# A change to a kernel

A Trainium2 kernel in raw Bass. Each change is traced through the code before it is run; then its result is given, and at the end why.

## The inputs

From the reference program:

~~~python
kernel_name = 'mk_sandwich_d4_jaxref_r8_13de20'
~~~

The reference program's inputs, by name, type and shape:

~~~text
L0_attn_x: float32 [8, 256, 128]
L0_attn_A_log: float32 [128]
L0_attn_B_w: float32 [128, 128]
L0_attn_B_b: float32 [128]
L0_attn_C_w: float32 [128, 128]
L0_attn_C_b: float32 [128]
L0_attn_norm_g: float32 [128]
L0_attn_norm_b: float32 [128]
L0_attn_ff1_w: float32 [64, 192]
L0_attn_ff1_b: float32 [64]
L0_attn_ff2_w: float32 [64, 192]
L0_attn_ff2_b: float32 [64]
L0_attn_ta_w: float32 [64, 192]
L0_attn_ta_b: float32 [64]
L0_attn_tb_w: float32 [64, 192]
L0_attn_tb_b: float32 [64]
L0_attn_out_w: float32 [128, 64]
L0_attn_out_b: float32 [128]
L0_ffn_w_freq_real: float32 [128, 128]
L0_ffn_w_freq_imag: float32 [128, 128]
L0_ffn_bias: float32 [128]
L1_attn_W_in: float32 [128, 128]
L1_attn_W_out: float32 [128, 128]
L1_attn_A_log: float32 [128, 16]
L1_attn_B_ssm: float32 [128, 16]
L1_attn_C_ssm: float32 [128, 16]
L1_attn_dt_log: float32 [128]
L1_attn_D_ssm: float32 [128]
L1_ffn_Wr: float32 [128, 8]
L1_ffn_br: float32 [8]
L1_ffn_W1: float32 [8, 128, 512]
L1_ffn_b1: float32 [8, 512]
L1_ffn_W2: float32 [8, 512, 128]
L1_ffn_b2: float32 [8, 128]
L2_attn_Wq: float32 [128, 128]
L2_attn_Wk: float32 [128, 128]
L2_attn_Wv: float32 [128, 128]
L2_attn_Wo: float32 [128, 128]
L2_attn_delta: float32 [128]
L2_attn_G1: float32 [128, 64]
L2_attn_G2: float32 [64, 128]
L2_attn_norm_w: float32 [128]
L2_ffn_W_lin: float32 [128, 128]
L2_ffn_b_lin: float32 [128]
L2_ffn_gate_w: float32 [8, 128]
L2_ffn_left: float32 [8, 128, 4]
L2_ffn_right: float32 [8, 4, 128]
L3_attn_W_in: float32 [128, 772]
L3_attn_conv_w: float32 [4, 512]
L3_attn_conv_b: float32 [512]
L3_attn_dt_bias: float32 [4]
L3_attn_A_log: float32 [4]
L3_attn_D: float32 [4]
L3_attn_norm_w: float32 [256]
L3_attn_W_out: float32 [256, 128]
L3_ffn_W_base: float32 [128, 128]
L3_ffn_b_base: float32 [128]
L3_ffn_Wd1: float32 [8, 128, 32]
L3_ffn_bd1: float32 [8, 32]
L3_ffn_Wd2: float32 [8, 32, 128]
L3_ffn_bd2: float32 [8, 128]
L3_ffn_Wa_down: float32 [8, 128, 64]
L3_ffn_ba_down: float32 [8, 64]
L3_ffn_Wa_up: float32 [8, 64, 128]
L3_ffn_ba_up: float32 [8, 128]
~~~

## The kernel

This version passes the check below. Parts that the changes do not touch are left out, as marked.

~~~python
from contextlib import ExitStack
import numpy as np
import concourse.bass as bass
from concourse import mybir
ALU = mybir.AluOpType
ACT = mybir.ActivationFunctionType
AX = mybir.AxisListType
F32 = mybir.dt.float32
I32 = mybir.dt.int32
U32 = mybir.dt.uint32
ds = bass.ds
P = 128
B, S, D = 8, 256, 128
TOK = B * S
# ... lines 15 to 19 left out
E = 8
# ... lines 21 to 23 left out
CAP = -(-12 * TOK // (10 * E))
# ... lines 25 to 27 left out
GATE_BITS = 30
FULL = [
# ... lines 30 to 34 left out
    ("same_expert", 128), ("earlier_tile", 128), ("iota8", E),
# ... lines 36 to 51 left out
class Seen:
    def __init__(self, eng, sem, per, turn=0):
        self.eng, self.sem, self.per, self.turn, self.k = eng, sem, per, turn, 0
    def wait(self, n=1):
        self.k += n
        self.eng.wait_ge(self.sem, self.turn * self.per + self.k)
    def again(self):
        self.eng.wait_ge(self.sem, self.turn * self.per + self.k)
    def step(self, ins):
        ins.then_inc(self.sem, 1)
        self.wait()
    def end(self):
        assert self.k == self.per, (self.sem, self.k, self.per)
class Stage(Seen):
    def wait(self, n=1):
        yield
        super().wait(n)
    def step(self, ins):
        ins.then_inc(self.sem, 1)
        yield from self.wait()
# ... lines 72 to 77 left out
class Memory:
    def __init__(self, nc, ctx):
        def sb(name, *shape, dt=F32):
            return ctx.enter_context(nc.sbuf_tensor(name, [P, *shape], dt))
# ... lines 82 to 95 left out
    def first_half(self, nc, ctx):
        def sb(name, *shape, dt=F32):
            return ctx.enter_context(nc.sbuf_tensor(name, [P, *shape], dt))
# ... lines 99 to 113 left out
        self.gatesT = sb("gates_by_expert", P)
    def W(self, name, rows=P):
        a, n = self.full_at[name]
        return self.full[0:rows, a:a + n]
# ... lines 118 to 129 left out
def setup(nc, m, x_in, full_in, rows_in, spread_in):
    with ExitStack() as ctx:
        ctx.callback(nc.all_engine_barrier)
        banks = psum_banks(nc, ctx, "setup_bank", 3)
# ... lines 134 to 136 left out
        early, late, exp_ready, arg_ready, step, halves, halves_copied, freq_sum = sems(
            nc, ctx, "early_params", "late_params", "exp_ready", "exp_argument_ready", "setup_step",
            "dft_halves", "dft_halves_copied", "freq_sum")
# ... lines 140 to 143 left out
        def _(sp):
# ... lines 145 to 148 left out
            sp.dma_start(m.spread[:, :], spread_in.broadcast_to([P, spread_in.shape[1]])).then_inc(late, 16)
        @block.scalar
        def _(act):
            arg = Seen(act, arg_ready, 0)
# ... lines 153 to 181 left out
        def _(dve):
            v = nc.vector
            s = Seen(dve, step, 0)
            e = Seen(dve, exp_ready, 0)
# ... lines 186 to 235 left out
def mean_var(v, s, st, w, src):
    for j in range(GT):
        last = v.bn_stats(st[:, j, :], src(j))
    yield from s.step(last)
# ... lines 240 to 243 left out
    yield from s.step(v.scalar_tensor_tensor(out=w[:, 3, :], in0=w[:, 3, :], scalar=0.25, in1=w[:, 3, :],
                                  op0=ALU.mult, op1=ALU.mult))
    yield from s.step(v.scalar_tensor_tensor(out=w[:, 1, :], in0=w[:, 4, :], scalar=1.0 / D, in1=w[:, 3, :],
                                  op0=ALU.mult, op1=ALU.add))
    return v.tensor_scalar(w[:, 2, :], w[:, 1, :], EPS, None, ALU.add)
def l0_states(nc, m):
    with ExitStack() as ctx:
# ... lines 251 to 260 left out
        def _(pool):
# ... lines 262 to 268 left out
            with pool.Fori(0, TURNS) as turn:
                by_turns(lambda n: part(turn, n))
        @block.vector
        def _(dve):
            v = nc.vector
            def part(turn, n):
# ... lines 275 to 285 left out
                for j in range(GT):
                    last = v.tensor_scalar(m.u[:, ds(g * GT + j, 1), :], m.x[:, ds(g * GT + j, 1), :],
                                           nrm[:, 0, j:j + 1], nrm[:, 5, j:j + 1], ALU.subtract, ALU.mult)
                yield from s.step(last)
                yield from rstd.wait()
                for j in range(GT):
                    last = v.tensor_scalar(xn[:, j, :], m.u[:, ds(g * GT + j, 1), :], nrm[:, 7, j:j + 1], None, ALU.mult)
                last.then_inc(xn_ready, 1)
# ... lines 294 to 297 left out
                for b in range(NB):
                    c = slice(b * S, (b + 1) * S)
                    last = v.scalar_tensor_tensor(out=bd[:, c], in0=banks[1][:, c], scalar=m.W("Bb"), in1=m.ainv[:, :],
                                                  op0=ALU.add, op1=ALU.mult)
                yield from s.step(last)
                for b in range(NB):
                    c = slice(b * S, (b + 1) * S)
                    last = v.tensor_tensor_scan(cs[:, c], m.W("ones")[:, 0:1].broadcast_to([P, S]), bd[:, c], 0.0,
                                                ALU.mult, ALU.add)
                yield from s.step(last)
                for b in range(NB):
                    c = slice(b * S, (b + 1) * S)
                    last = v.tensor_tensor(
                        m.states[:, :].rearrange("p (t b) -> p b t", b=B)[:, ds(g * NB + b, 1), :],
                        cs[:, c], m.apow[:, :], ALU.mult)
                yield from s.step(last)
                s.end()
            with dve.Fori(0, TURNS) as turn:
                by_turns(lambda n: part(turn, n))
        @block.tensor
        def _(pe):
            def part(turn, n):
                banks, (st, nrm, xn, xnT, bd, cs), (_, _, _, xn_ready, xnT_ps, xnT_ready, ball_ps) = streams[n]
                yield from Stage(pe, xn_ready, 1, turn).wait()
                for j in range(GT):
                    last = nc.tensor.transpose(banks[0][:, j * P:(j + 1) * P], xn[:, j, :], m.W("ident"))
                last.then_inc(xnT_ps, 1)
                yield from Stage(pe, xnT_ready, 1, turn).wait()
                nc.tensor.matmul(banks[1][:, :], m.W("BwT"), xnT[:, :], start=True, stop=True).then_inc(ball_ps, 1)
            with pe.Fori(0, TURNS) as turn:
                by_turns(lambda n: part(turn, n))
def l0_cell(nc, m):
    BT = 512 // (2 * B)
    PAIRS = S // (2 * BT)
    WARM, WARM_N = 5, 256
    with ExitStack() as ctx:
        ctx.callback(nc.all_engine_barrier)
        banks = psum_banks(nc, ctx, "cell_bank", 4)
# ... lines 336 to 345 left out
        def _(pe):
# ... lines 347 to 353 left out
            def fill(bank, x):
                sums = banks[bank][:, :].rearrange("p (t g b) -> p g t b", g=2, b=B)
                for g, (w, bias) in enumerate(((m.W("ffX"), m.row("ff_b")), (m.gateX[:, :], m.gate_b[0:1, :]))):
                    nc.tensor.matmul(sums[:, g], bias, m.row("one")[:, 0:BT * B], start=(g == 0), stop=False,
                                     skip_group_check=True)
                    nc.tensor.matmul(sums[:, g], w, x, start=False, stop=True, skip_group_check=True)
            fill(0, ssm[:, 0:BT * B])
            with pe.Fori(0, PAIRS) as turn:
                for k in range(2 * BT):
# ... lines 363 to 369 left out
                    nc.tensor.matmul(bank[:, c:c + B], m.ffH[:, :], h, start=False, stop=True, skip_group_check=True)
                    nc.tensor.matmul(bank[:, c + B:c + 2 * B], m.gateH[:, :], h, start=False, stop=True,
                                     skip_group_check=True).then_inc(sums_ready, 1)
# ... lines 373 to 378 left out
        def _(act):
# ... lines 380 to 383 left out
            with act.Fori(0, PAIRS) as turn:
# ... lines 385 to 390 left out
        def _(dve):
            v = nc.vector
            v.memset(ring[:, 0, :], 0.0).then_inc(mixed_ready, 1)
            with dve.Fori(0, PAIRS) as turn:
# ... lines 395 to 399 left out
                last = turn * (2 * BT + 1) + 2 * BT + 1
                dve.wait_ge(mixed_ready, last)
# ... lines 402 to 405 left out
class Norms:
    def __init__(self, nc, ctx, tag, per):
        sb = lambda name, *shape: ctx.enter_context(nc.sbuf_tensor(f"{tag}_{name}", [P, *shape], F32))
# ... lines 409 to 419 left out
    def scale(self, s, rstd, src, out):
# ... lines 421 to 424 left out
        for j in range(GT):
            last = v.tensor_scalar(out[:, j, :], src(j), self.w[:, 0, j:j + 1], self.w[:, 5, j:j + 1],
                                   ALU.subtract, ALU.mult)
        return last
    def add(self, s, rstd, src, out=None):
# ... lines 430 to 441 left out
def over(ap, n):
    return ap.unsqueeze(len(ap.shape)).broadcast_to([*ap.shape, n])
def transposed(nc, bank, src, ident):
    for j in range(GT):
        last = nc.tensor.transpose(bank[:, j * P:(j + 1) * P], src[:, j, :], ident)
    return last
def rows_out(nc, bank, bias, pairs):
    nc.tensor.matmul(bank[:, :].rearrange("p (j d) -> p j d", j=GT), bias[0], bias[1].unsqueeze(1).broadcast_to([1, GT, D]),
                     start=True, stop=False, skip_group_check=True)
    for j in range(GT):
        for n, (xT, w) in enumerate(pairs):
            last = nc.tensor.matmul(bank[:, j * P:(j + 1) * P], xT[:, j * P:(j + 1) * P], w, start=False, stop=True,
                                    skip_group_check=True)
    return last
def top2(v, s, p, k, iota, picked):
    K = k.shape
    mx, cand, one, rest = k[:, 0, :, 0:1], k[:, 1], k[:, 2], k[:, 3]
    src = p
    for n in range(2):
        yield from s.step(v.tensor_reduce(k[:, 0, :, 0], src, AX.X, ALU.max))
        yield from s.step(v.tensor_tensor(cand, src, over(k[:, 0, :, 0], E), ALU.is_lt))
        yield from s.step(v.scalar_tensor_tensor(out=cand, in0=cand, scalar=float(E), in1=iota, op0=ALU.mult, op1=ALU.add))
        yield from s.step(v.tensor_reduce(k[:, 0, :, 1], cand, AX.X, ALU.min))
        yield from s.step(v.tensor_tensor(k[:, 2 + 2 * n], cand, over(k[:, 0, :, 1], E), ALU.is_equal))
# ... lines 466 to 476 left out
def run_streams(nc, phase, **others):
    with ExitStack() as ctx:
# ... lines 479 to 481 left out
        def program(name):
            def _(eng):
                for prologue in [s[name + "_first"] for s in streams if name + "_first" in s]:
                    prologue(eng)
                with eng.Fori(0, TURNS) as turn:
# ... lines 487 to 496 left out
def l0_to_router(nc, m):
    def stream(ctx, n):
        banks = psum_banks(nc, ctx, f"mid_bank{n}_", 4)
        sb = lambda name, *shape: ctx.enter_context(nc.sbuf_tensor(f"{name}{n}", [P, *shape], F32))
# ... lines 501 to 520 left out
                nc.scalar.activation(xT[:, :], banks[1][:, :], ACT.Copy).then_inc(xT_ready, 1)
                if i == 1:
                    yield from Stage(act, xin_ps, 1, turn).wait()
                    nc.scalar.activation(xin[:, :], banks[2][:, :], ACT.Copy).then_inc(xin_ready, 1)
                    yield from Stage(act, ssm_ps, 1, turn).wait()
                    nc.scalar.activation(ssmT[:, :], banks[3][:, :], ACT.Copy).then_inc(ssm_ready, 1)
            nc.scalar.activation(m.xm[:, ds(g * GC, GC)], banks[1][:, :], ACT.Copy)
            yield from Stage(act, exp_arg, 1, turn).wait()
            nc.scalar.activation(k8[:, 7], k8[:, 6], ACT.Exp).then_inc(exp_ready, 1)
        def tensor(pe, turn):
            g = turn * STREAMS + n
            one = m.row("one")[:, 0:P]
            xn, xt = Stage(pe, norms.xn_ready, 3, turn), Stage(pe, xT_ready, 3, turn)
            yield from Stage(pe, cell_ready, 1, turn).wait()
            rows_out(nc, banks[0], (one, m.row("out_b")), [(cellT, m.outW[:, :])]).then_inc(rows_ready, 1)
            yield from xn.wait()
            transposed(nc, banks[1], norms.xn, m.W("ident")).then_inc(xT_ps, 1)
            yield from xt.wait()
            rows_out(nc, banks[0], (one, m.row("f_bias")), [(xT, m.freq[:, :])]).then_inc(rows_ready, 1)
            yield from xn.wait()
            transposed(nc, banks[1], norms.xn, m.W("ident")).then_inc(xT_ps, 1)
            yield from xt.wait()
            nc.tensor.matmul(banks[2][:, :], m.W("WinT"), xT[:, :], start=True, stop=True).then_inc(xin_ps, 1)
            yield from Stage(pe, xin_ready, 1, turn).wait()
            nc.tensor.matmul(banks[3][:, :], m.diag[:, NS, :], xin[:, :], start=True, stop=False)
            sc = Stage(pe, scanned, NS, turn)
            for i in range(NS):
                yield from sc.wait()
                ins = nc.tensor.matmul(banks[3][:, :], m.diag[:, i, :], states[:, i % 4, :], start=False,
                                       stop=(i == NS - 1))
                ins.then_inc(scan_used if i < NS - 1 else ssm_ps, 1)
            yield from Stage(pe, ssm_ready, 1, turn).wait()
            for j in range(GT):
                ins = nc.tensor.matmul(banks[0][:, j * P:(j + 1) * P], ssmT[:, j * P:(j + 1) * P], m.W("WoutT"),
                                       start=True, stop=True)
            ins.then_inc(rows_ready, 1)
            yield from xn.wait()
            transposed(nc, banks[1], norms.xn, m.W("ident")).then_inc(xT_ps, 1)
            yield from xt.wait()
            nc.tensor.matmul(banks[2][:, 0:GT * E].rearrange("p (j e) -> p j e", j=GT), one,
                             m.row("br").unsqueeze(1).broadcast_to([1, GT, E]), start=True, stop=False,
                             skip_group_check=True)
            for j in range(GT):
                ins = nc.tensor.matmul(banks[2][:, j * E:(j + 1) * E], xT[:, j * P:(j + 1) * P], m.W("Wr"),
                                       start=False, stop=True, skip_group_check=True)
            ins.then_inc(logits_ready, 1)
        def vector(dve, turn):
            g = turn * STREAMS + n
            v = nc.vector
            s, rows = Stage(dve, step, 51, turn), Stage(dve, rows_ready, 3, turn)
            rstd, used = Stage(dve, norms.rstd_ready, 6, turn), Stage(dve, scan_used, NS - 1, turn)
            group = m.x[:, ds(g * GT, GT), :]
            yield from s.step(v.tensor_copy(norms.x[:, :, :], group))
            yield from rows.wait()
            yield from s.step(v.tensor_tensor(norms.xn[:, :, :], banks[0][:, :].rearrange("p (j d) -> p j d", j=GT),
                                   m.u[:, ds(g * GT, GT), :], ALU.add))
            yield from norms.add(s, rstd, lambda j: norms.xn[:, j, :])
            yield from norms.normed(s, rstd)
            yield from rows.wait()
            yield from norms.add(s, rstd, tiles_of(banks[0]))
            yield from norms.normed(s, rstd)
            yield from Stage(dve, xin_ready, 1, turn).wait()
            for i in range(NS):
                if i >= 4:
                    yield from used.wait()
                v.tensor_tensor_scan(states[:, i % 4, :], m.abar[:, i, :], xin[:, :], 0.0, ALU.mult, ALU.add)\
                    .then_inc(scanned, 1)
            yield from rows.wait()
            yield from norms.add(s, rstd, tiles_of(banks[0]))
            yield from norms.normed(s, rstd)
            yield from Stage(dve, logits_ready, 1, turn).wait()
            yield from softmax8(v, s, None, banks[2][:, 0:GT * E].rearrange("p (j e) -> p j e", j=GT), k8, exp_arg,
                     Stage(dve, exp_ready, 1, turn))
            yield from top2(v, s, k8[:, 5], k8, m.W("iota8").unsqueeze(1).broadcast_to([P, GT, E]), picked[:, :, :])
            yield from s.step(v.tensor_tensor(k8[:, 1], k8[:, 5], picked[:, :, :], ALU.mult))
            yield from s.step(v.tensor_scalar(picked[:, :, :], picked[:, :, :], -1.0, None, ALU.add))
            v.tensor_tensor(m.gates[:, :, :].rearrange("p e j -> p j e")[:, ds(g * GT, GT), :],
                            picked[:, :, :], k8[:, 1], ALU.add)
            yield from s.step(v.tensor_copy(group, norms.x[:, :, :]))
            s.end()
# ... lines 601 to 613 stand in the diff
        @block.tensor
# ... lines 615 to 660 stand in the diff
            dve.wait_ge(back, 1)
            s.step(v.tensor_copy(m.gates[:, :, :].rearrange("p e j -> p (e j)"), banks[2][:, 0:P]))
def experts(nc, m, w1_in, b1_in, w2_in, b2_in):
    PAIRS, QUARTERS, HT = E // 2, TOK // 512, HID // P
    with ExitStack() as ctx:
        ctx.callback(nc.all_engine_barrier)
        banks = psum_banks(nc, ctx, "moe_bank", 8)
        sb = lambda name, *shape: ctx.enter_context(nc.sbuf_tensor(name, [P, *shape], F32))
        w1, w2, b1 = sb("w1", 2, HID), sb("w2", 2, HT, D), sb("b1", 2, HT)
        hid, gate, b2, gT = sb("hidden", 2, HT, 512), sb("pair_gates", 2, TILES), sb("b2", D), sb("gates_rows", TOK)
        loaded0, loaded1, b2_loaded, turned, gT_ready, bias_ps, bias_ready, gate_ready, hid_ps, hid_ready, out_ps, added = sems(
            nc, ctx, "even_expert_loaded", "odd_expert_loaded", "b2_loaded", "gates_rows_ps", "gates_rows_ready", "moe_bias_ps", "moe_bias_ready",
            "pair_gates_ready", "hidden_ps", "hidden_ready", "expert_out_ps", "expert_added")
        loaded = loaded0, loaded1
        block = ctx.enter_context(nc.Block())
        @block.sync
        def _(sp):
            def load(turn, k):
                e = turn * 2 + k
                sp.dma_start(w1[:, k, :], w1_in[ds(e, 1)].rearrange("e d h -> d (e h)")).then_inc(loaded[k], 16)
                sp.dma_start(w2[:, k, :, :], w2_in[ds(e, 1)].rearrange("e p t d -> p (e t) d")).then_inc(loaded[k], 16)
                sp.dma_start(b1[:, k, :], b1_in[:, ds(e, 1), :].rearrange("p e t -> p (e t)")).then_inc(loaded[k], 16)
            load(0, 0)
            load(0, 1)
            sp.dma_start(b2[0:E, :], b2_in).then_inc(b2_loaded, 16)
            with sp.Fori(1, PAIRS) as turn:
                for k in range(2):
                    sp.wait_ge(out_ps, turn * (2 * QUARTERS) - 2 * QUARTERS + (k + 1) * QUARTERS)
                    load(turn, k)
        @block.tensor
        def _(pe):
            for j in range(TILES):
                if j % 4 == 0 and j >= 8:
                    pe.wait_ge(gT_ready, j // 4 - 1)
                ins = nc.tensor.transpose(banks[(j // 4) % 2][0:E, (j % 4) * P:(j % 4 + 1) * P], m.gates[:, :, j], m.W("ident"))
                if j % 4 == 3:
                    ins.then_inc(turned, 1)
            pe.wait_ge(b2_loaded, 16)
            for j in range(TILES):
                if j % 4 == 0:
                    pe.wait_ge(gT_ready, j // 4 + 1)
                ins = nc.tensor.matmul(banks[4 + j // 4][:, (j % 4) * P:(j % 4 + 1) * P], gT[0:E, j * P:(j + 1) * P],
                                       b2[0:E, :], start=True, stop=True)
                if j % 4 == 3:
                    ins.then_inc(bias_ps, 1)
            pe.wait_ge(bias_ready, QUARTERS)
            with pe.Fori(0, PAIRS) as turn:
                N = 2 * QUARTERS
                def hidden(i):
                    k, q = i // QUARTERS, i % QUARTERS
                    if q == 0:
                        pe.wait_ge(loaded[k], turn * 48 + 48)
                    for t in range(HT):
                        if i > 0:
                            pe.wait_ge(hid_ready, turn * (N * HT) + (i - 1) * HT + t + 1)
                        nc.tensor.matmul(banks[t][:, :], w1[:, k, t * P:(t + 1) * P], m.xm[:, q * 512:(q + 1) * 512],
                                         start=True, stop=True).then_inc(hid_ps, 1)
                def down(i):
                    k = i // QUARTERS
                    pe.wait_ge(hid_ready, turn * (N * HT) + (i + 1) * HT)
                    if i == 0:
                        pe.wait_ge(gate_ready, turn + 1)
                    if i >= 2:
                        pe.wait_ge(added, turn * N + i - 1)
                    for j in range(4):
                        for t in range(HT):
                            ins = nc.tensor.matmul(banks[4 + i % 2][:, j * P:(j + 1) * P],
                                                   hid[:, i % 2, t, j * P:(j + 1) * P], w2[:, k, t, :],
                                                   start=(t == 0), stop=(t == HT - 1))
                    ins.then_inc(out_ps, 1)
                hidden(0)
                for i in range(N):
                    if i + 1 < N:
                        hidden(i + 1)
                    down(i)
        @block.scalar
        def _(act):
            with act.Fori(0, PAIRS) as turn:
                N = 2 * QUARTERS
                for i in range(N):
# ... lines 741 to 747 left out
        def _(dve):
# ... lines 749 to 756 left out
            with dve.Fori(0, PAIRS) as turn:
# ... lines 758 to 773 left out
def layer2(nc, m):
    def stream(ctx, n):
        banks = psum_banks(nc, ctx, f"l2_bank{n}_", 4)
# ... lines 777 to 781 left out
        sb = lambda name, *shape: ctx.enter_context(nc.sbuf_tensor(f"l2_{name}{n}", [P, *shape], F32))
# ... lines 783 to 837 left out
        def tensor(pe, turn):
# ... lines 839 to 842 left out
            T = lambda j: slice(j * P, (j + 1) * P)
# ... lines 844 to 872 left out
            for j in range(GT):
                for h in range(2):
                    rows = slice(64 * h, 64 * h + 64)
                    ins = mm(b_o[rows, T(j)], v_sb[:, j * P + 64 * h:j * P + 64 * h + 64], am[:, h, T(j)],
                             start=True, stop=(j % 2 == 0), skip_group_check=True)
                if j % 2:
                    ins = mm(b_o[:, T(j)], state[:, j // 2, :], qt[:, T(j)], start=False, stop=True,
                             skip_group_check=True)
# ... lines 881 to 901 left out
            for j in range(GT):
                ins = mm(b_rows[:, T(j)], lowT[:, T(j)], m.W("right"), start=False, stop=True, skip_group_check=True)
            ins.then_inc(sem["rows_ready"], 1)
        def vector(dve, turn):
# ... lines 906 to 914 left out
            for b in range(NB):
                cols = slice(b * S, (b + 1) * S)
                last = v.tensor_tensor_scan(c[:, cols], m.W("ones")[:, 0:1].broadcast_to([P, S]), l[:, cols], 0.0,
                                            ALU.mult, ALU.add)
            yield from s.step(last)
# ... lines 920 to 936 left out
            for h, b_a in enumerate((b_a0, b_a1)):
                yield from ap.wait()
                v.tensor_tensor(J(am[:, h, :]), J(b_a[:, :]), m.W("tri").unsqueeze(1).broadcast_to([P, GT, P]),
# ... lines 940 to 958 left out
            yield from top2(v, s, k8[:, 5], k8, m.W("iota8").unsqueeze(1).broadcast_to([P, GT, E]), picked[:, :, :])
# ... lines 960 to 974 left out
def layer3(nc, m, out):
    def stream(ctx, n):
        banks = psum_banks(nc, ctx, f"l3_bank{n}_", 4)
        sb = lambda name, *shape: ctx.enter_context(nc.sbuf_tensor(f"l3_{name}{n}", [P, *shape], F32))
# ... lines 979 to 997 left out
        T = lambda j: slice(j * P, (j + 1) * P)
# ... lines 999 to 1005 left out
        def sync(sp, streams):
            rows = out.rearrange("b t d -> (b t) d").rearrange("(j p) d -> p j d", p=P)
            with sp.Fori(0, TURNS) as turn:
# ... lines 1009 to 1015 left out
        def gpsimd(pool, turn):
# ... lines 1017 to 1025 left out
            t.tensor_tensor(xd[:, :, :], xh[:, :, :], m.bc("D3").unsqueeze(1).broadcast_to([P, GT, INNER]), ALU.mult)\
# ... lines 1027 to 1032 left out
        def scalar(act, turn):
# ... lines 1034 to 1063 left out
            for j in range(GT):
                ins = A(sz[:, j, :], y[:, j, :], ACT.Square, accum_out=ssq[:, 0, j:j + 1])
# ... lines 1066 to 1073 left out
            for e in range(E):
                yield from rec.wait()
                for b in range(NB):
                    part = banks[REC[e % 4]][:, b * S:(b + 1) * S]
                    ins = A(part, part, ACT.Square,
                            bias=m.W("bd2")[:, e:e + 1], accum_out=loss[:, b, e:e + 1])
# ... lines 1080 to 1086 left out
        def tensor(pe, turn):
# ... lines 1088 to 1102 left out
            for k in range(2):
                if k == 1:
                    yield from z.wait()
                for j in (2 * k, 2 * k + 1):
                    o = banks[k][:, (j % 2) * INNER:(j % 2 + 1) * INNER]
                    mm(o, one[:, 0:P], m.row("convb")[:, 0:INNER], start=True, stop=False, skip_group_check=True)
                    for i in range(4):
                        ins = mm(o, x_tile(j, i), m.convW[:, i, 0:INNER], start=False, stop=True, skip_group_check=True)
                ins.then_inc(sem["xh_ps"], 1)
            for k in range(2):
# ... lines 1113 to 1115 left out
                mm(o[:, :], m.row("convb")[:, chans], one, start=True, stop=False, skip_group_check=True)
                for i in range(4):
                    ins = mm(N2(o[:, :]), m.convW[:, i, chans], x_all(i), start=False, stop=True,
                             skip_group_check=True)
# ... lines 1120 to 1125 left out
            for h, k in enumerate(HEAD):
                for j in range(GT):
                    i = j * NH3 + h
                    ins = mm(banks[k][:, T(j)], ident[0:16, i:i + 1].broadcast_to([16, P]), dAT[0:16, :],
# ... lines 1130 to 1182 left out
            for b in range(NB):
                mm(banks[2][:, b * S:(b + 1) * S].rearrange("p (j d) -> p j d", j=2), one[:, 0:P],
                   brow[0:1, b, :].unsqueeze(1).broadcast_to([1, 2, P]), start=(b == 0), stop=False,
                   skip_group_check=True)
            for j in range(GT):
                mm(banks[2][:, T(j)], x_tile(j), m.W("Wbase"), start=False, stop=True, skip_group_check=True)
            yield from on_("a_ready").wait()
            for j in range(GT):
                ins = mm(banks[2][:, T(j)], aT[:, T(j)], wup[:, j // 2, :], start=False, stop=True,
                         skip_group_check=True)
            ins.then_inc(sem["rows_ready"], 1)
        def vector(dve, turn):
# ... lines 1195 to 1203 left out
            every = lambda ap: ap.unsqueeze(1).broadcast_to([P, GT, NH3])
# ... lines 1205 to 1217 left out
            for h, k in enumerate(HEAD):
                yield from rp.wait()
                for b in range(NB):
                    v.tensor_tensor_scan(decay[:, b, h, 0:S], banks[k][:, b * S:(b + 1) * S], m.W("eye_wide"), 0.0,
                                         ALU.mult, ALU.add)
                    last = v.tensor_tensor_scan(decay[:, b, h, S:S + P], banks[k][:, b * S + P:(b + 1) * S],
                                                m.W("ident"), 0.0, ALU.mult, ALU.add)
                last.then_inc(sem["scanned"], 1)
            yield from on_("scanned", NH3).wait(NH3)
            yield from on_("cb_ps").wait()
            for b in range(NB):
                v.tensor_tensor(mixT[:, b], decay[:, b],
                                banks[1 + b][:, 0:S + P].unsqueeze(1).broadcast_to([P, NH3, S + P]), ALU.mult)\
# ... lines 1231 to 1245 left out
            for j in range(GT):
                last = v.scalar_tensor_tensor(out=y[:, j, 0:P], in0=banks[0][:, T(j)], scalar=ssq[:, 2, j:j + 1],
                                              in1=norms.xn[:, j, :], op0=ALU.mult, op1=ALU.add)
            yield from s.step(last)
# ... lines 1250 to 1255 left out
            yield from s.step(v.tensor_tensor(tt(2), tt(0), over(tot[:, 1, :, 0], E), ALU.is_gt))
            yield from s.step(v.scalar_tensor_tensor(out=tt(2), in0=tt(2), scalar=float(E),
                                          in1=m.W("iota8").unsqueeze(1).broadcast_to([P, NB, E]),
# ... lines 1259 to 1261 left out
            for b in range(NB):
                oh = lambda count, r=P: tot[0:r, 3, b, :].unsqueeze(1).broadcast_to([r, count, E])
# ... lines 1264 to 1267 left out
                last = v.tensor_reduce(bdn[:, b:b + 1], tt(4)[:, 0, :], AX.X, ALU.add)
                if b == 0:
                    yield from s.step(last)
            last.then_inc(sem["down_ready"], 1)
            for b in range(NB):
                oh = lambda count, r=P: tot[0:r, 3, b, :].unsqueeze(1).broadcast_to([r, count, E])
# ... lines 1274 to 1277 left out
                last = v.tensor_tensor(brow[0:1, b, :], brow[0:1, b, :], m.row("bbase"), ALU.add)
                if b == 0:
                    yield from s.step(last)
            last.then_inc(sem["up_ready"], 1)
# ... lines 1282 to 1305 left out
def _layout(a):
# ... lines 1307 to 1317 left out
    t["time"] = np.broadcast_to(np.arange(S, dtype=np.float32), (128, S))
# ... lines 1319 to 1322 left out
    t["same_expert"] = (n[:, None] // TILES == n[None, :] // TILES).astype(np.float32)
    t["earlier_tile"] = t["same_expert"] * (n[:, None] < n[None, :])
    t["iota8"] = np.broadcast_to(np.arange(E, dtype=np.float32), (128, E))
# ... lines 1326 to 1379 left out
    for name, width in FULL:
        assert t[name].shape == (128, width), (name, t[name].shape)
    for name, width in ROWS + SPREAD:
        assert t[name].shape == (1, width), (name, t[name].shape)
# ... lines 1384 to 1406 left out
~~~

## The check

Each version is built for the chip and then run in the instruction-level simulator with its race detector on. The run must end, and the outputs must be finite and agree with the reference within bounds. A version can fail by a data race, a semaphore race, a deadlock, NaN or inf, wrong values, a read of memory that it has not written, or a refusal by the build. The simulator fills memory that was never written with NaN and refuses most reads of bytes that still belong to an earlier tile.

## Change 1, to the kernel above

~~~diff
--- before.py
+++ after.py
@@ -601,13 +601,17 @@
         return dict(gpsimd=gpsimd, scalar=scalar, tensor=tensor, vector=vector)
     run_streams(nc, stream)
 def capacity(nc, m):
+    DIGIT = 3
+    OPTIONS, DIGITS = (1 << DIGIT) - 1, GATE_BITS // DIGIT
+    assert DIGITS * DIGIT == GATE_BITS
     with ExitStack() as ctx:
         ctx.callback(nc.all_engine_barrier)
         banks = psum_banks(nc, ctx, "cap_bank", 3)
         sb = lambda name, *shape, dt=F32: ctx.enter_context(nc.sbuf_tensor(name, [P, *shape], dt))
-        bit, thr, cand = sb("cap_bit", 1, dt=I32), sb("cap_threshold", 1, dt=I32), sb("cap_candidate", 1, dt=I32)
+        digits, cand = sb("cap_digits", OPTIONS, dt=I32), sb("cap_candidates", OPTIONS, dt=I32)
+        thr, reach = sb("cap_threshold", 1, dt=I32), sb("cap_reach", OPTIONS)
         more = sb("cap_more", 1, dt=I32)
-        hit, eq, before, count = sb("cap_hit", P), sb("cap_equal", P), sb("cap_before", P), sb("cap_count", 4)
+        hit, eq, before, count = sb("cap_hit", P), sb("cap_equal", P), sb("cap_before", P), sb("cap_count", OPTIONS + 2)
         turned, step, counted, summed, kept, back, gT_copied, gT_ps = sems(
             nc, ctx, "gates_turned", "cap_step", "counted", "summed", "kept", "kept_back", "slices_copied", "slices_ps")
         block = ctx.enter_context(nc.Block())
@@ -615,46 +619,50 @@
         def _(pe):
             nc.tensor.transpose(banks[0][:, 0:P], m.gates[:, :, :].rearrange("p e j -> p (e j)"), m.W("ident"))\
                 .then_inc(turned, 1)
-            with pe.Fori(0, GATE_BITS) as i:
+            with pe.Fori(0, DIGITS) as i:
                 pe.wait_ge(counted, i + 1)
-                nc.tensor.matmul(banks[1][:, 0:1], m.W("same_expert"), count[:, 0:1], start=True, stop=True)\
+                nc.tensor.matmul(banks[1][:, 0:OPTIONS], m.W("same_expert"), count[:, 0:OPTIONS], start=True, stop=True)\
                     .then_inc(summed, 1)
-            pe.wait_ge(counted, GATE_BITS + 1)
-            nc.tensor.matmul(banks[1][:, 1:2], m.W("same_expert"), count[:, 1:2], start=True, stop=False,
-                             skip_group_check=True)
-            nc.tensor.matmul(banks[1][:, 1:2], m.W("earlier_tile"), before[:, P - 1:P], start=False, stop=True,
+            pe.wait_ge(counted, DIGITS + 1)
+            nc.tensor.matmul(banks[1][:, OPTIONS:OPTIONS + 1], m.W("same_expert"), count[:, OPTIONS:OPTIONS + 1],
+                             start=True, stop=False, skip_group_check=True)
+            nc.tensor.matmul(banks[1][:, OPTIONS:OPTIONS + 1], m.W("earlier_tile"), before[:, P - 1:P], start=False, stop=True,
                              skip_group_check=True).then_inc(summed, 1)
             pe.wait_ge(kept, 1)
             nc.tensor.transpose(banks[2][:, 0:P], m.gatesT[:, :], m.W("ident")).then_inc(back, 1)
         @block.vector
         def _(dve):
             v = nc.vector
-            v.memset(bit[:, :], float(1 << (GATE_BITS - 1)))
+            for n in range(OPTIONS):
+                v.memset(digits[:, n:n + 1], float((n + 1) << (GATE_BITS - DIGIT)))
             v.memset(thr[:, :], 0.0)
             dve.wait_ge(turned, 1)
             s0 = Seen(dve, step, 1)
             s0.step(v.tensor_copy(m.gatesT[:, :], banks[0][:, 0:P]))
-            with dve.Fori(0, GATE_BITS) as i:
-                s = Seen(dve, step, 4, i)
+            with dve.Fori(0, DIGITS) as i:
+                s = Seen(dve, step, 5, i)
                 s.k = 1
-                s.step(v.tensor_tensor(cand[:, :], thr[:, :], bit[:, :], ALU.bitwise_or))
-                v.tensor_scalar(hit[:, :], m.gatesT[:, :], cand[:, :].bitcast(F32), None, ALU.is_ge, ALU.add,
-                                accum_out=count[:, 0:1]).then_inc(counted, 1)
+                s.step(v.tensor_tensor(cand[:, :], thr[:, :].broadcast_to([P, OPTIONS]), digits[:, :], ALU.bitwise_or))
+                for n in range(OPTIONS):
+                    last = v.tensor_scalar(hit[:, :], m.gatesT[:, :], cand[:, n:n + 1].bitcast(F32), None, ALU.is_ge,
+                                           ALU.add, accum_out=count[:, n:n + 1])
+                last.then_inc(counted, 1)
                 dve.wait_ge(summed, i + 1)
-                s.step(v.scalar_tensor_tensor(out=more[:, :], in0=banks[1][:, 0:1], scalar=float(CAP), in1=bit[:, :],
-                                              op0=ALU.is_ge, op1=ALU.mult))
+                s.step(v.tensor_scalar(reach[:, :], banks[1][:, 0:OPTIONS], float(CAP), None, ALU.is_ge, ALU.add,
+                                       accum_out=count[:, OPTIONS + 1:OPTIONS + 2]))
+                s.step(v.tensor_tensor(more[:, :], count[:, OPTIONS + 1:OPTIONS + 2], digits[:, 0:1], ALU.mult))
                 s.step(v.tensor_tensor(thr[:, :], thr[:, :], more[:, :], ALU.bitwise_or))
-                s.step(v.tensor_scalar(bit[:, :], bit[:, :], 1, None, ALU.logical_shift_right))
-                assert s.k == 5
+                s.step(v.tensor_scalar(digits[:, :], digits[:, :], DIGIT, None, ALU.logical_shift_right))
+                assert s.k == 6
             s = Seen(dve, step, 0)
-            s.k = 1 + 4 * GATE_BITS
+            s.k = 1 + 5 * DIGITS
             limit = thr[:, :].bitcast(F32)
             s.step(v.tensor_scalar(eq[:, :], m.gatesT[:, :], limit, None, ALU.is_equal))
             s.step(v.tensor_tensor_scan(before[:, :], m.W("ones"), eq[:, :], 0.0, ALU.mult, ALU.add))
-            v.tensor_scalar(hit[:, :], m.gatesT[:, :], limit, None, ALU.is_gt, ALU.add, accum_out=count[:, 1:2])\
+            v.tensor_scalar(hit[:, :], m.gatesT[:, :], limit, None, ALU.is_gt, ALU.add, accum_out=count[:, OPTIONS:OPTIONS + 1])\
                 .then_inc(counted, 1)
-            dve.wait_ge(summed, GATE_BITS + 1)
-            s.step(v.tensor_scalar(before[:, :], before[:, :], banks[1][:, 1:2], float(CAP), ALU.add, ALU.is_le))
+            dve.wait_ge(summed, DIGITS + 1)
+            s.step(v.tensor_scalar(before[:, :], before[:, :], banks[1][:, OPTIONS:OPTIONS + 1], float(CAP), ALU.add, ALU.is_le))
             s.step(v.tensor_tensor(eq[:, :], eq[:, :], before[:, :], ALU.mult))
             s.step(v.tensor_tensor(hit[:, :], hit[:, :], eq[:, :], ALU.add))
             v.tensor_tensor(m.gatesT[:, :], m.gatesT[:, :], hit[:, :], ALU.mult).then_inc(kept, 1)
~~~

### Trace

1. The diff hunk by hunk.
- Head of `capacity`: adds `DIGIT = 3`, `OPTIONS = 7`, `DIGITS = 10` and an assert that 10 × 3 equals `GATE_BITS`.
- Buffers: `bit` becomes `digits` [P,7] I32; `cand` widens to [P,7] I32; `thr` and `more` stay [P,1] I32; `reach` [P,7] F32 is new; `count` goes from 4 to 9 columns.
- PE: the loop runs 10 trips; the matmul reads `count[:, 0:7]` and writes `banks[1][:, 0:7]`; the tail pair moves to column 7, behind `counted >= 11`.
- DVE setup: seven memsets, one per column of `digits`.
- DVE loop: one OR, seven compares into `hit` with accumulators in `count` columns 0 to 6, one `counted` increment, then four stepped instructions. `Seen(dve, step, 5, i)` replaces period 4.
- DVE tail: base `1 + 5 * DIGITS`, column 7 in place of column 1, `summed >= DIGITS + 1`.

2. Do the initial digits hold exact integers? `float((n + 1) << (GATE_BITS - DIGIT))` gives 1·2^27 to 7·2^27. The largest is 939524096, 0x38000000, with a three-bit significand, so fp32 holds it exactly and it fits int32. The columns are `n:n + 1` for n = 0 to 6, so all seven are written.

3. Who orders those memsets and `v.memset(thr[:, :], 0.0)` before the first OR? Between them stands `s0.step(v.tensor_copy(m.gatesT[:, :], banks[0][:, 0:P]))`, which increments `step` on completion and waits for 1. The Trainium skill describes the VectorE queue as strict FIFO, and the copy is the last entry of that queue before the wait. The memsets are ahead of it.

4. The `step` counts. On trip i the object starts with `k = 1` and turn·per = 5i.
- Trip 0: OR waits 2, reach 3, `more` 4, `thr` 5, shift 6. `assert s.k == 6` holds.
- Trip 5 starts from 26 increments: the waits are 27 to 31.
- Trip 9 starts from 46: the waits are 47 to 51.
- The tail has `s.k = 1 + 50`, and its first wait is 52, matching the 52nd increment.
Each wait value needs every increment issued so far, all from DVE, and each is waited before the next. No other increment can meet it.

5. `counted` and `summed`. DVE raises `counted` once per trip, on the seventh compare (`last.then_inc(counted, 1)`). PE trip 0 waits 1, trip 5 waits 6, trip 9 waits 10. PE raises `summed` once per trip, and DVE waits `i + 1`: 1, 6, 10. In the tail, the `is_gt` compare raises `counted` to 11, PE waits `DIGITS + 1` = 11, only the second matmul raises `summed` to 11, and DVE waits 11. No cycle arises.

6. Does the single increment cover all seven accumulators? The first six compares carry no semaphore. They stand before the seventh on one VectorE FIFO, and the seventh increments at its completion, including its accumulator write to `count[:, 6:7]`. PE then reads `count[:, 0:7]` with all columns written.

7. Can seven consecutive writes of `hit[:, :]` race? They are write-after-write on one engine with no semaphore between. None of the seven reads `hit`, nor any `count` column; their inputs are `m.gatesT` and `cand`, both written before a completed `step` wait. The skill warns of stale read-after-write between neighbouring VectorE instructions, and that warning needs a reader. Each write uses the same address pattern, start partition and length in a strict FIFO, so a later stream follows the earlier one. The value of `hit` is discarded: its next use is the tail's overwrite with `is_gt`, after several completed waits. Whether the detector objects to an unordered overwrite by one engine is not settled by a printed line; this is the residual uncertainty.

8. Is `count` overwritten while PE reads it? Trip i+1 rewrites columns 0 to 6 only after `dve.wait_ge(summed, i + 1)`, and `summed` rises when the matmul that read them completes. The reach accumulator uses column 8 and the tail uses column 7; neither lies in 0:7. Nine columns, `OPTIONS + 2`, hold indices 0 to 8.

9. Bank 1 between engines. DVE reads `banks[1][:, 0:OPTIONS]` in the reach instruction and completes it through `s.step` before anything later in the trip. The next PE write waits for the following `counted`, which comes after that. The last trip's read likewise precedes `counted` = 11. The tail pair starts with `start=True` on column 7, which clears bits for the bank, and the second accumulates there. Columns 0 to 6 are no longer needed. No collision and no lost sum.

10. Operand forms.
- `thr[:, :].broadcast_to([P, OPTIONS])` repeats a [P,1] operand along the free dimension; the OR has int32 on both inputs and output, so it passes raw bits.
- `cand[:, n:n + 1].bitcast(F32)` is a 4-byte [P,1] scalar at a 4-byte offset.
- The reach compare has one PSUM input and an fp32 SBUF output and accumulator.
- `more` multiplies fp32 `count[:, 8:9]` by int32 `digits[:, 0:1]`, both in SBUF from partition 0. The skill says integer streams are converted to fp32; an integer up to 7 times a power of two is exact.
- The shift is a raw int32 logical shift by 3.
The accumulator is written by the preceding stepped instruction, so the new read of column 8 has a wait directly before it.

11. Is the selected digit the right one? Gates are non-negative values no larger than one, so bit patterns order as floats and stay below 2^30. Candidates are `thr | (n+1)·unit`, increasing in n, with clear bits under the previous digit. Counts therefore fall with n, and `is_ge` CAP is true for a prefix. CAP is ceil(24576/80) = 308. The sum of the prefix is r in 0 to 7, and `r * unit` ORed into `thr` is the largest reachable digit. For example, if candidates 1 to 5 reach 308 on trip 0, `more` = 5·2^27. Units run 2^27, 2^24, ..., trip 5 has 2^12, and trip 9 has 2^0. This is the result three single-bit trips would leave.

12. What of an expert with fewer than 308 positive gates? Positive candidates do not reach CAP, so `thr` remains 0. Should tiny candidates be treated as zero, the prefix stays monotone and `thr` stays subnormal, below any real gate; nothing positive is dropped. The skill does not give the compare's subnormal treatment.

13. Names and space. `bit` has no remaining use in the printed function, and the tail's `limit`, `eq`, `before` and `hit` remain declared. Growth is some tens of bytes per partition before padding, too small for a sum.

14. Weighing. Counts, columns, ranges and digit arithmetic all agree, and no certain fault was met. The riskiest new access is the unsynchronised repeated write of `hit`; it is a discarded output in one FIFO, and the increment `last.then_inc(counted, 1)` followed by `dve.wait_ge(summed, i + 1)` closes it before any later use. The forecast is that the check passes, with a data-race report on `hit` as the main alternative.

Verdict before the run: it passes the check (chance of passing: 83 in 100).

### Result

The version failed with a data race.

~~~text
RaceCondition: Single-core race (core 0)
WRITE(cap_hit) without proper synchronization with prior op WRITE(cap_hit) which is DVE instruction #994, but this WRITE is only synchronized with DVE instructions through #993.
Prior Instruction I-2832 : DVE TensorScalarPtr wait:S[cap_step]>=R[DVE_tmp_2829] out=[dt.float32@cap_hit_set:[[128, 128], [1, 128]], dt.float32@cap_count_set:[[9, 128], [1, 1]]] in=[dt.float32@gates_by_expert_set:[[128, 128], [1, 128]], dt.float32@cap_candidates_set:[[7, 128], [1, 1]]] op0=AluOpType.is_ge reverse0=False op1=AluOpType.add reverse1=False apply_transpose=False is_tensor_scalar_addr=False is_scalar_tensor_tensor=False is_tensor_tensor_scan=False negate_second_output=False 
Current Instruction I-2833 : DVE TensorScalarPtr out=[dt.float32@cap_hit_set:[[128, 128], [1, 128]], dt.float32@cap_count_set+1:[[9, 128], [1, 1]]] in=[dt.float32@gates_by_expert_set:[[128, 128], [1, 128]], dt.float32@cap_candidates_set+1:[[7, 128], [1, 1]]] op0=AluOpType.is_ge reverse0=False op1=AluOpType.add reverse1=False apply_transpose=False is_tensor_scalar_addr=False is_scalar_tensor_tensor=False is_tensor_tensor_scan=False negate_second_output=False 
Prior Instruction Traceback:
  File
~~~

## Trying a fix

The message sets the current write of `cap_hit`, I-2833, against the prior write of it, I-2832, which is DVE instruction #994; the current one is synchronized only through #993. Their outputs `cap_count_set` and `cap_count_set+1` identify the compares for n = 0 and n = 1. The traceback is cut after "File". In the change's `for n in range(OPTIONS)` loop all seven compares write `hit[:, :]`, and only the seventh has an increment, so nothing orders one full overwrite after another. Step 7 of the trace saw this pair and wrongly let queue order excuse it. A repair needs either a wait or an explicit drain between compares, or separate outputs. The masks are discarded, so separate outputs suffice and leave the `step` counts alone. The other printed loops in `capacity` write distinct columns.

~~~diff
--- before.py
+++ after.py
@@ -613,4 +613,5 @@
         more = sb("cap_more", 1, dt=I32)
         hit, eq, before, count = sb("cap_hit", P), sb("cap_equal", P), sb("cap_before", P), sb("cap_count", OPTIONS + 2)
+        masks = sb("cap_masks", OPTIONS, P)
         turned, step, counted, summed, kept, back, gT_copied, gT_ps = sems(
             nc, ctx, "gates_turned", "cap_step", "counted", "summed", "kept", "kept_back", "slices_copied", "slices_ps")
@@ -645,5 +646,5 @@
                 s.step(v.tensor_tensor(cand[:, :], thr[:, :].broadcast_to([P, OPTIONS]), digits[:, :], ALU.bitwise_or))
                 for n in range(OPTIONS):
-                    last = v.tensor_scalar(hit[:, :], m.gatesT[:, :], cand[:, n:n + 1].bitcast(F32), None, ALU.is_ge,
+                    last = v.tensor_scalar(masks[:, n, :], m.gatesT[:, :], cand[:, n:n + 1].bitcast(F32), None, ALU.is_ge,
                                            ALU.add, accum_out=count[:, n:n + 1])
                 last.then_inc(counted, 1)
~~~

Each compare now writes its own 128 columns of `masks` and its own column of `count`, so no two in a trip overlap. The next trip rewrites them only after `summed`, which follows `counted` on the seventh compare. `hit` is first written in the tail. The new buffer takes 7 × 128 × 4 = 3584 bytes per partition, likely less than `l0_to_router` holds in its own scope. A fault later in the loop could still show, but its counts and columns recount correctly. Chance of passing: 90 in 100.

The patched version passed the check.

The run confirms that separate rows of `masks` end the reported race in the simulator; the patched version was not run on a chip. The patch cures it: no two compares in a trip share an output. It adds no wait and gives up 3584 bytes per partition. The space comparison with `l0_to_router` guessed at left-out lines. Of "other printed loops", `Fori` loops do rewrite the same columns, with waits between trips.

## Why change 1 failed

The message supplies the rule: a VectorE write over bytes that an earlier VectorE instruction wrote needs a synchronization that covers that instruction; queue order does not count. Before the change each trip had one compare, and the `summed` wait and four steps stood before the next. No printed line reads the loop's masks, so the code shows only the checker objecting, and no result depended on the overlap. A chip was not run.

The trace in hindsight. Step 7 found the exact place and then closed it with "Each write uses the same address pattern, start partition and length in a strict FIFO, so a later stream follows the earlier one". That takes queue order for a wait on the earlier write, which the checker asks for. Step 6's conclusion still holds: the patched version keeps the one increment for all seven accumulators and passed. The Trainium skill's VectorE page says that a next operation that is not held starts earlier, and that the DRAIN is no data-visibility fence; the hazard it measures there is a read after a write.

The step's other argument, that `hit` is discarded, is sound for values but is no ordering. Its claim that the next use of `hit` is the tail's overwrite holds only for the last trip: on every other trip the next trip's compares write `hit` first, after the `summed` wait. The printed code showed the contrast: loops that write `xn[:, j, :]` share one increment over disjoint slices, and the patched version gives the compares the same form with `masks[:, n, :]`.

Step 14 repeated the error: `counted` and `summed` order uses after the seventh compare, not the seven among themselves.

Step 11 also calls the gates non-negative. The router subtracts one from `picked` and adds the product, so an expert that was not picked likely has a gate of -1; the end of `top2` is left out. The digit search survives this, because a negative gate never reaches a positive candidate. The recounted waits of steps 4 and 5 are right.

To carry over. When one VectorE instruction becomes an unrolled run with a single increment at its end, check that every output of the run, discarded ones included, has its own bytes, or that a wait covering the earlier write, or an explicit drain, stands before the next write of the same bytes. This checker does not accept VectorE's queue order between two writes of the same bytes.
